# A change to a kernel

A Trainium2 kernel in raw Bass. Each change is traced through the code before it is run; then its result is given, and at the end why.

## The inputs

The reference program's inputs, by name, type and shape:

~~~text
L0_attn_x: float32 [1, 2048, 128]
L0_attn_W_q: float32 [128, 1024]
L0_attn_W_k: float32 [128, 1024]
L0_attn_W_v: float32 [128, 1024]
L0_attn_W_o: float32 [1024, 128]
L0_ffn_router_w: float32 [8, 128]
L0_ffn_expert_bias: float32 [8]
L0_ffn_w1: float32 [8, 256, 128]
L0_ffn_w3: float32 [8, 256, 128]
L0_ffn_w2: float32 [8, 128, 256]
L0_ffn_sw1: float32 [2, 256, 128]
L0_ffn_sw3: float32 [2, 256, 128]
L0_ffn_sw2: float32 [2, 128, 256]
L1_attn_A_log: float32 [128, 16]
L1_attn_W_delta: float32 [128, 128]
L1_attn_W_B: float32 [128, 16]
L1_attn_W_C: float32 [128, 16]
L1_attn_ln_gamma: float32 [128]
L1_attn_ln_beta: float32 [128]
L1_attn_W_ctx: float32 [128, 128]
L1_attn_context_scale: float32 []
L1_attn_W_imp: float32 [128, 128]
L1_ffn_Wr: float32 [128, 8]
L1_ffn_W1: float32 [8, 128, 512]
L1_ffn_b1: float32 [8, 512]
L1_ffn_W2: float32 [8, 512, 128]
L1_ffn_b2: float32 [8, 128]
~~~

## The kernel

This version passes the check below. Parts that the changes do not touch are left out, as marked.

~~~python
from contextlib import ExitStack
import concourse.bass as bass
from concourse import mybir
P = 128
D = 128
T = 2048
NT = T // P
GT = 4
G = GT * P
NG = NT // GT
H, DK = 16, 64
NP = H // 2
E0, NSH, HID = 8, 2, 256
NS = 16
LAG = 3
RS = 4
E1, FF = 8, 512
NF = FF // P
# ... lines 19 to 37 left out
    first = [j for j in mine if j in STAGE1]
# ... lines 39 to 44 left out
class Steps:
    def __init__(self, eng, sem, base=0):
        self.eng, self.sem, self.base, self.n = eng, sem, base, 0
    def mark(self, ins):
        ins.then_inc(self.sem, 1)
        self.n += 1
    def wait(self):
        self.eng.wait_ge(self.sem, self.base + self.n)
def sandwich(nc, a, out):
    with ExitStack() as ctx:
        def sb(name, shape, dt=F32):
            return ctx.enter_context(nc.sbuf_tensor(name, shape, dt))
        def sem(name):
            return ctx.enter_context(nc.semaphore(name))
        bank = [ctx.enter_context(nc.psum_tensor(f"bank{i}", [P, G], F32)) for i in range(8)]
        ident = sb("ident", [P, P])
# ... lines 61 to 65 left out
        ones = sb("ones", [P, P])
        x = sb("x", [P, NT, D])
        xn = sb("xn", [P, NT, D])
        xT = sb("xT", [P, T])
# ... lines 70 to 74 left out
        r_mv = sb("r_mv", [P, GT, 2])
        r_var = sb("r_var", [P, GT])
        r_rstd = sb("r_rstd", [P, GT])
        r_val = sb("r_val", [P, GT, D])
        r_new = sb("r_new", [P, GT, D])
# ... lines 80 to 86 left out
        Wo = sb("Wo", [P, NP, D])
        Wk_hi, Wk_lo, Wv_hi, Wv_lo = [sb(n, [P, H * DK], F32R) for n in ("Wk_hi", "Wk_lo", "Wv_hi", "Wv_lo")]
        xt_hi, xt_lo = sb("xt_hi", [P, P], F32R), sb("xt_lo", [P, P], F32R)
        w1T = sb("w1T", [P, E0 + NSH, HID])
        w3T = sb("w3T", [P, E0 + NSH, HID])
        w2T = sb("w2T", [P, E0 + NSH, 2, D])
        routerT = sb("routerT", [P, E0])
        bias = sb("bias", [P, NT, E0])
# ... lines 95 to 101 left out
        W_delta = sb("W_delta", [P, D])
        W_BC3 = sb("W_BC3", [P, 96])
        W_ctx = sb("W_ctx", [P, D])
# ... lines 105 to 116 left out
        bc = sb("bc", [96, T], BF16)
        bc_mid = sb("bc_mid", [96, G], BF16)
        bc_rest = r_val[0:96].rearrange("p k d -> p (k d)")
# ... lines 120 to 122 left out
        b1s = sb("b1s", [P, 2, NF])
        b2s = sb("b2s", [1, 2 * D])
        pooled = sb("pooled", [P, 2])
        pool_part = sb("pool_part", [P, NG])
        lg = sb("lg", [1, 8])
        top8 = sb("top8", [1, 8])
        idx8 = sb("idx8", [1, 8], U32)
# ... lines 130 to 135 stand in the diff
        def part(n):
            at[0] += n
            assert at[0] <= ARENA
            return arena[:, at[0] - n:at[0]]
        xt = [part(P) for _ in range(2)]
        q_pad = [part(NP * 2 * P).rearrange("p (n r t) -> p n r t", n=NP, r=2) for _ in range(2)]
        v_tok = [part(H * DK) for _ in range(2)]
        k_T = part(NP * P)
        k_tok = part(H * DK)
        a_T = part(H * P)
        w_T = part(NP * P)
        w_tok = part(H * DK)
        b_T = part(H * P)
        o_T = part(NP * P)
        q_T = [part(NP * P) for _ in range(2)]
        S_sb, C_sb = [part(NP * P).rearrange("p (n c) -> p n c", n=NP) for _ in range(2)]
        attention_only.close()
        mixture_only = ExitStack()
        def mx(name, shape, dt=F32):
            return mixture_only.enter_context(nc.sbuf_tensor(name, shape, dt))
        w1_hi, w3_hi, w1_lo, w3_lo = [mx(n, [P, E0 + NSH, HID], F32R) for n in ("w1_hi", "w3_hi", "w1_lo", "w3_lo")]
        xT_hi, xT_lo = mx("xT_hi", [P, T], F32R), mx("xT_lo", [P, T], F32R)
# ... lines 158 to 165 stand in the diff
        at[0] = 0
        delta, dx, y_T = [part(T) for _ in range(3)]
        drive = part(RS * G).rearrange("p (b t) -> p b t", b=RS)
        c_sb = part(RS * G).rearrange("p (b t) -> p b t", b=RS)
        hs = part(RS * G).rearrange("p (b t) -> p b t", b=RS)
        hc = part(RS * G).rearrange("p (b t) -> p b t", b=RS)
        soft = [hc[:, g, :] for g in range(NG - 1)] + [z_all[:, 0:G]]
        y_n, z_T, ctx_v = [arena[:, i * 2 * G:(i + 1) * 2 * G].rearrange("p (b t) -> p b t", b=2)
# ... lines 174 to 186 stand in the diff
        wo_in = sem("wo_in")
        moe_in = sem("moe_in")
        ssm_in = sem("ssm_in")
        wr_in = sem("wr_in")
# ... lines 191 to 196 left out
        xT_ready = sem("xT_ready")
# ... lines 198 to 259 left out
        dexp_ready = sem("dexp_ready")
        wrow_ready = sem("wrow_ready")
        w1_in = [sem(f"w1_in{k}") for k in range(2)]
        w2_in = [sem(f"w2_in{k}") for k in range(2)]
# ... lines 264 to 279 stand in the diff
        @block.sync
        def _(sp):
            def load_x(g):
                sp.dma_start(x[:, GT * g:GT * g + GT, :], x_dram[:, GT * g:GT * g + GT, :]).then_inc(x_in[g], 16)
            load_x(0)
            sp.dma_start(ident[:], a["ident"]).then_inc(ident_in, 16)
# ... lines 286 to 293 left out
            sp.dma_start(bias[:], a["bias"]).then_inc(moe_in, 16)
# ... lines 295 to 314 left out
            for k in range(2):
                sp.dma_start(b2s[0:1, k * D:(k + 1) * D], a["b2"][bass.ds(e[k], 1), :]).then_inc(b2_in, 16)
# ... lines 317 to 319 left out
            for k in range(2):
                sp.dma_start(w2s[:, k, :], a["W2"][bass.ds(e[k], 1)].rearrange("a p f -> p (a f)")).then_inc(w2_in[k], 16)
            for g in range(NG):
                sp.wait_ge(x_final, g + 1)
# ... lines 324 to 326 left out
        def _(pool):
            pool.memset(neg_half[:], -0.5).then_inc(const_set, 1)
            pool.memset(q_pad[0][:], 0.0).then_inc(pad_zeroed, 1)
            pool.memset(q_pad[1][:], 0.0).then_inc(pad_zeroed, 1)
            pool.memset(S_sb[:], 0.0).then_inc(pad_zeroed, 1)
            pool.memset(C_sb[:], 0.0).then_inc(pad_zeroed, 1)
# ... lines 333 to 341 stand in the diff
                pool.wait_ge(n_var_ready, g + 1)
                pool.tensor_tensor(n_rstd[:, t], n_var[:, t], neg_half[:, 0:GT], ALU.pow).then_inc(n_rstd_ready, 1)
            def result_rstd(n, cols):
                pool.wait_ge(r_var_ready, n + 1)
                pool.tensor_tensor(r_rstd[:, 0:cols], r_var[:, 0:cols], neg_half[:, 0:cols],
                                   ALU.pow).then_inc(r_rstd_ready, 1)
            def next_rstd(n, cols):
                pool.wait_ge(m_var_ready, n + 1)
                pool.tensor_tensor(m_rstd[:, 0:cols], m_var[:, 0:cols], neg_half[:, 0:cols],
                                   ALU.pow).then_inc(m_rstd_ready, 1)
            with pool.Fori(0, NT) as t:
                result_rstd(t, 1)
                next_rstd(t, 1)
            def lower_part(e):
                pool.wait_ge(w_hi_ready, e + 1)
                for full, hi, lo in ((w1T, w1_hi, w1_lo), (w3T, w3_hi, w3_lo)):
                    ins = pool.tensor_tensor(lo[:, e, :], full[:, e, :], hi[:, e, :].bitcast(F32), ALU.subtract)
                ins.then_inc(w_split_ready, 1)
            for e in range(E0 + NSH):
# ... lines 361 to 364 left out
            with pool.Fori(0, NG) as g:
                result_rstd(g + NT, GT)
                next_rstd(g + NT, GT)
            def delta_x(g):
                pool.wait_ge(delta_ready, g + 1)
                pool.tensor_tensor(dx[:, g * G:(g + 1) * G], delta[:, g * G:(g + 1) * G], xT[:, g * G:(g + 1) * G],
                                   ALU.mult).then_inc(dx_ready, 1)
            for g in range(NG - 1):
                delta_x(g)
            def state_group(g):
                for n in range(NS):
# ... lines 376 to 378 left out
                    if not (isinstance(step, int) and step < RS):
                        pool.wait_ge(yacc_done, step - (RS - 1))
                    pool.tensor_tensor(hc[:, n % RS, :], hs[:, n % RS, :], c_sb[:, n % RS, :],
                                       ALU.mult).then_inc(hc_done, 1)
                    if isinstance(g, int) and n == 2 * RS:
                        delta_x(NG - 1)
            state_group(0)
            with pool.Fori(1, NG) as g:
                state_group(g)
            for i in range(NG + 2):
# ... lines 389 to 392 left out
                    pool.wait_ge(m_var_ready, NT + NG + i - 1)
                    pool.tensor_tensor(t_rstd[:, i - 2, :], m_var[:], neg_half[:, 0:GT], ALU.pow).then_inc(m_rstd_ready, 1)
                if 1 <= i <= NG:
# ... lines 396 to 403 stand in the diff
                for g in groups:
                    n = NG * layer + g
                    if layer == 0:
# ... lines 407 to 409 left out
                    if n >= 2:
                        pe.wait_ge(xT_ready, n - 1)
                    for k in range(GT):
                        last = pe.transpose(bank[6 + g % 2][:, k * P:(k + 1) * P], xn[:, GT * g + k, :], ident[:])
# ... lines 414 to 420 left out
            def attention_slot(s, odd, first=False, last=False, inter=True):
                now, old = odd, 1 - odd
                def bank_free(job):
                    n = use_of(s, job)
                    if not (isinstance(n, int) and n == 1):
# ... lines 426 to 430 left out
                def w_job(w):
# ... lines 432 to 443 left out
                    for i in range(4):
                        p = 4 * w + i
                        for r in range(2):
                            h = 2 * p + r
                            ins = pe.matmul(b[DK * r:DK * r + DK, i * P:(i + 1) * P], k_tok[:, h * DK:(h + 1) * DK],
                                            a_T[:, h * P:(h + 1) * P], start=(i == 0), stop=not inter,
                                            skip_group_check=True)
                    if inter:
                        for i in range(4):
                            p = 4 * w + i
                            ins = pe.matmul(b[:, i * P:(i + 1) * P], S_sb[:, p, :], q_T[old][:, p * P:(p + 1) * P],
                                            start=False, stop=True, skip_group_check=True)
# ... lines 456 to 471 left out
                def wide_projection(job, w_hi, w_lo):
                    bank_free(job)
                    b = bank[bank_of(job)]
                    cols = slice(G * int(job[-1]), G * int(job[-1]) + G)
# ... lines 476 to 489 left out
                if not first:
                    w_job(0)
                    w_job(1)
                    if not last:
                        if not inter:
                            pe.wait_ge(xT_ready, NG)
# ... lines 496 to 528 left out
                if not first:
                    for n in range(2):
# ... lines 531 to 547 left out
                        if inter:
                            for i in range(4):
                                p = 4 * n + i
                                ins = pe.matmul(b[:, i * P:(i + 1) * P], C_sb[:, p, :],
                                                q_T[old][:, p * P:(p + 1) * P], start=False, stop=True,
                                                skip_group_check=True)
# ... lines 554 to 581 left out
            def logits(g):
                pe.wait_ge(xT_ready, NG + g + 1)
# ... lines 584 to 590 left out
            def expert_out(g, e):
# ... lines 592 to 598 left out
                for k in range(GT):
                    for m in range(2):
                        ins = pe.matmul(b[:, k * P:(k + 1) * P], hid[:, e % 2, m, k * P:(k + 1) * P],
                                        w2T[:, e, m, :], start=(k == 0 and m == 0 and e <= E0), stop=(m == 1),
                                        skip_group_check=True)
# ... lines 604 to 609 left out
            def state_projections(g):
                pe.wait_ge(xT_ready, g + (2 * NG + 1))
                cols = xT[:, g * G:(g + 1) * G] if isinstance(g, int) else xT[:, bass.ds(g * G, G)]
                pe.matmul(bank[6][:], W_delta[:], cols, start=True, stop=True).then_inc(z_filled, 1)
                pe.matmul(bank[7][0:96, :], W_BC3[:], cols, start=True, stop=True).then_inc(bc_filled, 1)
            def expert_group(g):
                first = isinstance(g, int)
                for e in range(E0 + NSH):
                    for m in range(2):
# ... lines 619 to 627 left out
                        x_hi, x_lo = xT_hi[:, bass.ds(g * G, G)], xT_lo[:, bass.ds(g * G, G)]
# ... lines 629 to 647 left out
            def y_sum(g, n):
# ... lines 649 to 651 left out
                pe.matmul(bank[5][:], ident[:], hc[:, n % RS, :], start=(n == 0), stop=(n == NS - 1),
                          skip_group_check=True).then_inc(yacc_done, 1)
            def state_group(g):
                first = isinstance(g, int)
                for n in range(NS):
# ... lines 657 to 666 left out
                    elif not (first and n < 3 * RS):
                        pe.wait_ge(drive_done, step - (RS - 1))
# ... lines 669 to 674 left out
                    if n >= LAG:
                        y_sum(g, n - LAG)
                    elif not first:
                        y_sum(g - 1, NS - LAG + n)
# ... lines 679 to 681 left out
            with pe.Fori(1, NG) as g:
                state_group(g)
            for n in range(NS - LAG, NS):
                y_sum(NG - 1, n)
            def tail_in(g):
# ... lines 687 to 689 left out
                for k in range(GT):
                    ins = pe.transpose(bank[g % 2][:, k * P:(k + 1) * P], y_T[:, g * G + k * P:g * G + (k + 1) * P],
                                       ident[:])
# ... lines 693 to 695 left out
            for i in range(NG + 2):
                if i < NG:
# ... lines 698 to 700 left out
                    for k in range(GT):
                        ins = pe.transpose(bank[2 + i % 2][:, k * P:(k + 1) * P], y_n[:, i % 2, k * P:(k + 1) * P],
                                           ident[:])
# ... lines 704 to 706 left out
                if i >= 2:
                    o = i - 2
                    pe.wait_ge(xn_ready, 2 * NG + o + 1)
                    if o >= 2:
                        pe.wait_ge(xT_ready, 3 * NG + o - 1)
                    for k in range(GT):
                        ins = pe.transpose(bank[4 + o % 2][:, k * P:(k + 1) * P], xn[:, GT * o + k, :], ident[:])
# ... lines 714 to 721 left out
                    ins.then_inc(ctx_filled, 1)
            pe.wait_ge(wr_in, 16)
            pe.wait_ge(pooled_ready, 1)
            pe.matmul(bank[0][0:1, 0:E1], pooled[:, 1:2], Wr[:], start=True, stop=True).then_inc(lg_filled, 1)
# ... lines 726 to 756 stand in the diff
                for g in groups:
                    act.wait_ge(xT_filled, NG * layer + g + 1)
                    act.activation(xT[:, g * G:(g + 1) * G], bank[6 + g % 2][:], ACT.Copy).then_inc(xT_ready, 1)
            input_copies(0, [0])
            def tile_input(s, odd):
                act.wait_ge(xT_ready, 1 if isinstance(s, int) and s < GT else NG)
                act.activation(xt[odd], xT[:, s * P:(s + 1) * P] if isinstance(s, int) else xT[:, bass.ds(s * P, P)],
                               ACT.Copy).then_inc(xt_ready, 1)
            def attention_slot(s, odd, first=False, last=False):
# ... lines 766 to 769 left out
                def copy_padded(job):
                    act.wait_ge(filled[bank_of(job)], use_of(s, job))
                    p = slice(4 * int(job[-1]), 4 * int(job[-1]) + 4)
                    act.activation(q_T[now][:, p.start * P:p.stop * P], bank[bank_of(job)][:], ACT.Copy)
                    for r in range(2):
                        half = slice(DK * r, DK * r + DK)
# ... lines 776 to 789 left out
                if not last:
                    copy("v0", v_tok[now][:, 0:G])
                    copy("v1", v_tok[now][:, G:2 * G])
                    if not (isinstance(s, int) and s == NT - 1):
# ... lines 794 to 804 left out
            with act.Fori(0, (NT - 2) // 2 - 1) as i:
# ... lines 806 to 812 left out
            def next_copy(g):
# ... lines 814 to 816 left out
                act.activation(dst, bank[6][:], ACT.Copy).then_inc(xT_ready, 1)
# ... lines 818 to 833 left out
            def softplus_terms(groups, source):
# ... lines 835 to 840 left out
                for n, g in enumerate(groups):
                    act.wait_ge(z_step, base + len(groups) + n + 1)
                    act.activation(soft[g], soft[g], ACT.Ln, bias=1.0).then_inc(zlog_ready, 1)
# ... lines 844 to 857 left out
            def state_group(g):
                first = isinstance(g, int)
                for n in range(NS):
# ... lines 861 to 868 left out
                    if not (first and n < RS):
                        act.wait_ge(hc_done, step - (RS - 1))
                    act.activation(c_sb[:, n % RS, :], bank[2][:], ACT.Copy).then_inc(C_copied_out, 1)
# ... lines 872 to 875 left out
                    if not (first and n < 2):
                        o = (n - 2) % NS
                        act.activation(state[:, o:o + 1], hs[:, o % RS, G - 1:G], ACT.Copy).then_inc(state_saved, 1)
                    if n == LAG and not first:
                        y_copy(g - 1)
                    if n == LAG and first:
# ... lines 882 to 885 left out
            with act.Fori(1, NG) as g:
                state_group(g)
            y_copy(NG - 1)
            def normed(dst, src, scale, bias):
                for k in range(GT):
                    ins = act.activation(dst(k), src(k), ACT.Identity, scale=scale[:, k:k + 1], bias=bias[:, k:k + 1])
                return ins
            for i in range(NG + 3):
# ... lines 894 to 910 left out
                if i < NG:
# ... lines 912 to 914 left out
                    act.activation(z_T[:, i % 2, :], bank[2 + i % 2][:], ACT.Identity, scale=gamma[:, 0:1],
                                   bias=beta[:, 0:1]).then_inc(zT_ready, 1)
                if i >= 3:
                    o = i - 3
                    if i == NG + 2:
                        act.preload_act_table(ACT.Gelu)
                    act.wait_ge(xT_filled, 3 * NG + o + 1)
# ... lines 922 to 933 stand in the diff
            def normalise(g):
                dve.wait_ge(n_rstd_ready, g + 1)
                for k in range(GT):
                    t = GT * g + k
                    ins = dve.tensor_scalar(xn[:, t, :], x[:, t, :], n_mv[:, t, 0:1], n_rstd[:, t:t + 1],
                                            ALU.subtract, ALU.mult)
                ins.then_inc(xn_ready, 1)
            def weight_split(w, hi, lo, done):
                kv_steps.mark(dve.tensor_copy(hi[:], w[:]))
                kv_steps.wait()
                dve.tensor_tensor(lo[:], w[:], hi[:].bitcast(F32), ALU.subtract).then_inc(done, 1)
            def tile_split(t):
                cols = xT[:, t * P:(t + 1) * P] if isinstance(t, int) else xT[:, bass.ds(t * P, P)]
                dve.tensor_copy(xt_hi[:], cols).then_inc(xt_step, 1)
                dve.wait_ge(xt_step, t + 1)
                dve.tensor_tensor(xt_lo[:], cols, xt_hi[:].bitcast(F32), ALU.subtract).then_inc(xt_split_ready, 1)
            kv_steps = Steps(dve, kv_step)
            for g in range(NG):
# ... lines 952 to 954 left out
                n_steps.mark(ins)
                n_steps.wait()
                for k in range(GT):
                    ins = dve.bn_aggr(n_mv[:, GT * g + k, :], n_stats[:, GT * g + k, :])
                n_steps.mark(ins)
                n_steps.wait()
                dve.tensor_scalar(n_var[:, GT * g:GT * g + GT], n_mv[:, GT * g:GT * g + GT, 1],
                                  EPS, None, ALU.add).then_inc(n_var_ready, 1)
                if g != 1:
                    normalise(max(g - 1, 0))
                if g == 0:
                    dve.wait_ge(wk_in, 16)
                    weight_split(Wk, Wk_hi, Wk_lo, Wk_split_ready)
                    dve.wait_ge(xT_ready, 1)
# ... lines 969 to 972 left out
            def row_stats(steps, srcs, stats, mv, var, var_ready):
# ... lines 974 to 976 left out
                steps.mark(ins)
                steps.wait()
# ... lines 979 to 981 left out
                steps.mark(ins)
                steps.wait()
                dve.tensor_scalar(var[:, 0:k_all], mv[:, 0:k_all, 1], EPS, None, ALU.add).then_inc(var_ready, 1)
            def scaled(dsts, srcs, mv, rstd):
                for k, (dst, src) in enumerate(zip(dsts, srcs)):
                    ins = dve.tensor_scalar(dst, src, mv[:, k, 0:1], rstd[:, k:k + 1], ALU.subtract, ALU.mult)
                return ins
            def result_stats(steps, srcs):
                row_stats(steps, srcs, r_stats, r_mv, r_var, r_var_ready)
# ... lines 991 to 994 left out
            def attention_slot(s, first=False, last=False):
# ... lines 996 to 1020 left out
                if not first:
                    y = bank[bank_of("y")][:, 0:D]
                    dve.wait_ge(filled[bank_of("y")], use_of(s, "y"))
                    steps = Steps(dve, y_step, (s - 1) * 5)
# ... lines 1025 to 1031 left out
                    steps.wait()
# ... lines 1033 to 1036 left out
                    scaled([row_n], [r_new[:, 0, :]], m_mv, m_rstd).then_inc(xn_row_ready, 1)
# ... lines 1038 to 1050 left out
            def split_x(g):
                cols = slice(g * G, (g + 1) * G)
                x_steps.mark(dve.tensor_copy(xT_hi[:, cols], xT[:, cols]))
                x_steps.wait()
# ... lines 1055 to 1057 left out
            dve.wait_ge(xT_ready, 2 * NG)
            route = Steps(dve, route_step)
            def step(ins):
                route.mark(ins)
                route.wait()
            def wide(v):
                return v.unsqueeze(2).to_broadcast([P, NT, E0])
            def route_choice(c):
# ... lines 1066 to 1077 left out
                else:
                    dve.tensor_tensor(gate[:, 0, :], top[:, 1, :], top[:, 0, :], ALU.subtract).then_inc(gate_dif, 1)
# ... lines 1080 to 1087 left out
            def new_rows(steps, g, srcs, n_result):
# ... lines 1089 to 1091 left out
                steps.wait()
                steps.mark(dve.tensor_tensor(r_new[:], rows, r_val[:], ALU.add))
                steps.wait()
# ... lines 1095 to 1119 left out
            def split_bc(g):
                cols = slice(g * G, (g + 1) * G) if isinstance(g, int) else bass.ds(g * G, G)
# ... lines 1122 to 1125 left out
                head.wait()
                head.mark(dve.tensor_tensor(bc_rest, bank[7][0:96, :], bc[:, cols], ALU.subtract))
                head.wait()
                head.mark(dve.tensor_copy(bc_mid[:], bc_rest))
                head.wait()
                dve.memset(wait_slot_v[:, 1:2], 0.0)
                dve.tensor_copy(bc[32:64, cols], bc_mid[32:64, :])
                dve.tensor_tensor(bc[64:96, cols], bc_rest[64:96, :], bc_mid[64:96, :],
                                  ALU.subtract).then_inc(bc_ready, 1)
            def delta_of(g, z):
                cols = slice(g * G, (g + 1) * G)
                dve.wait_ge(zlog_ready, g + 1)
                dve.scalar_tensor_tensor(out=delta[:, cols], in0=z, scalar=0.0, in1=soft[g],
                                         op0=ALU.max, op1=ALU.add).then_inc(delta_ready, 1)
            def expert_group(g):
                first = isinstance(g, int)
                steps = None if first else Steps(dve, moe_step, (g - 1) * 6)
                for e in range(E0 + NSH):
# ... lines 1144 to 1161 left out
                    if not first:
# ... lines 1163 to 1173 left out
                        elif e == 9:
# ... lines 1175 to 1179 left out
            with dve.Fori(1, NG) as g:
                expert_group(g)
            last_steps = Steps(dve, moe_step, (NG - 1) * 6)
            add_expert(NG - 1, E0 + NSH - 1)
            dve.wait_ge(acc_done, NG * (E0 + 1))
            result_stats(last_steps, moe_rows)
# ... lines 1186 to 1190 left out
            dve.tensor_scalar(negA[:], expA[:], -1.0, None, ALU.mult).then_inc(negA_ready, 1)
# ... lines 1192 to 1194 left out
            def state_group(g):
                first = isinstance(g, int)
                def drive_n(n):
# ... lines 1198 to 1200 left out
                    two = first and n < 2 * RS
                    if not (first and n < RS):
                        dve.wait_ge(scan_done, g * NS + n - (RS - 1))
                    dve.tensor_tensor(drive[:, n % RS, :], dx[:, bass.ds(g * G, G)],
                                      bank[B_bank[n % 2 if two else n % RS]][:], ALU.mult).then_inc(drive_done, 1)
                drive_n(0)
                for n in range(NS):
# ... lines 1208 to 1212 left out
                    if not (first and n < RS):
                        dve.wait_ge(state_saved, step - (RS - 1))
                        dve.wait_ge(hc_done, step - (RS - 1))
                    dve.tensor_tensor_scan(hs[:, n % RS, :], bank[3 + n % 2][:], drive[:, n % RS, :],
                                           state[:, n:n + 1], ALU.mult, ALU.add).then_inc(scan_done, 1)
                    if first and n == RS:
                        split_bc(NG - 1)
                    if first and n == RS + 1:
                        delta_of(NG - 1, bank[6][:])
            state_group(0)
            with dve.Fori(1, NG) as g:
                state_group(g)
            tail = Steps(dve, tail_step)
            def ctx_rows(g):
# ... lines 1227 to 1232 stand in the diff
            for i in range(NG + 2):
                if i < NG:
                    dve.wait_ge(ytok_filled, i + 1)
                    row_stats(tail, y_rows(i), y_stats, y_mv, y_var, y_var_ready)
                if i >= 2:
# ... lines 1238 to 1240 left out
                    ins = scaled([r_val[:, k, :] for k in range(GT)], ctx_rows(o), r_mv, r_rstd)
                    ins.then_inc(r_scaled, 1)
                    dve.wait_ge(r_scaled, o + 1)
                    tail.mark(dve.tensor_tensor(rows, rows, r_val[:], ALU.add))
                    tail.wait()
                    row_stats(tail, [rows[:, k, :] for k in range(GT)], m_stats, m_mv, m_var, m_var_ready)
                if i < NG:
                    dve.wait_ge(y_rstd_ready, i + 1)
                    bias_of(y_bias[:, i, :], y_mv, y_rstd[:, i, :]).then_inc(y_bias_ready, 1)
# ... lines 1250 to 1255 stand in the diff
            dve.wait_ge(xT_ready, 4 * NG)
            pick_steps = Steps(dve, pick_step)
            def pick_do(ins):
                pick_steps.mark(ins)
                pick_steps.wait()
            pick_do(dve.tensor_reduce(pooled[:, 0:1], pool_part[:], AX.X, ALU.add))
            dve.tensor_scalar(pooled[:, 1:2], pooled[:, 0:1], 1.0 / T, None, ALU.mult).then_inc(pooled_ready, 1)
            dve.wait_ge(lg_filled, 1)
            pick_do(dve.tensor_copy(lg[:], bank[0][0:1, 0:E1]))
            pick_do(dve.max(top8[:], lg[:]))
            dve.max_index(idx8[:], top8[:], lg[:]).then_inc(idx_ready, 1)
            dve.tensor_tensor(dif[:, 0:1], top8[:, 1:2], top8[:, 0:1], ALU.subtract).then_inc(dif_ready, 1)
            dve.wait_ge(dexp_ready, 1)
# ... lines 1269 to 1281 stand in the diff
                w1s_steps.mark(dve.tensor_copy(w1s_hi[:, k, :], w1s[:, k, :]))
                w1s_steps.wait()
                dve.tensor_tensor(w1s_lo[:, k, :], w1s[:, k, :], w1s_hi[:, k, :].bitcast(F32), ALU.subtract)\
# ... lines 1285 to 1315 stand in the diff
    import concourse.bacc as bacc
    from concourse.bass_utils import run_bass_kernel_spmd as run
    i = {k: np.asarray(v) for k, v in inputs.items()}
    later = np.triu(np.ones((P, P), np.float32))
# ... lines 1320 to 1323 left out
    arrays = {
        "x": i["L0_attn_x"].reshape(T, D),
        "ident": np.eye(P, dtype=np.float32),
        "mask": np.tile(later, (1, GT)),
        "W_q": i["L0_attn_W_q"], "W_k": i["L0_attn_W_k"], "W_v": i["L0_attn_W_v"], "W_o": i["L0_attn_W_o"],
        "routerT": i["L0_ffn_router_w"].T,
        "bias": np.broadcast_to(i["L0_ffn_expert_bias"], (P, NT, E0)),
# ... lines 1331 to 1333 left out
        "w2T": i["L0_ffn_w2"].reshape(E0, D, 2, P).transpose(3, 0, 2, 1),
        "sw2T": i["L0_ffn_sw2"].reshape(NSH, D, 2, P).transpose(3, 0, 2, 1),
# ... lines 1336 to 1338 left out
        "gamma": i["L1_attn_ln_gamma"].reshape(D, 1), "beta": i["L1_attn_ln_beta"].reshape(D, 1),
        "ctx_scale": np.broadcast_to(i["L1_attn_context_scale"].reshape(1, 1), (P, 1)),
        "Wr": i["L1_ffn_Wr"], "W1": i["L1_ffn_W1"],
        "b1": i["L1_ffn_b1"].reshape(E1, NF, P).transpose(0, 2, 1),
        "W2": i["L1_ffn_W2"].reshape(E1, NF, P, D).transpose(0, 2, 1, 3).reshape(E1, P, NF * D),
# ... lines 1344 to 1349 left out
    out = nc.dram_tensor("out_dram", (1, T, D), F32, kind="ExternalOutput").ap()
# ... lines 1351 to 1353 left out
~~~

## The check

Each version is built for the chip and then run in the instruction-level simulator with its race detector on. The run must end, and the outputs must be finite and agree with the reference within bounds. A version can fail by a data race, a semaphore race, a deadlock, NaN or inf, wrong values, a read of memory that it has not written, or a refusal by the build. The simulator fills memory that was never written with NaN and refuses most reads of bytes that still belong to an earlier tile.

## Change 1, to the kernel above

~~~diff
--- before.py
+++ after.py
@@ -130,6 +130,7 @@
         dif = sb("dif", [1, 4])
         wrow = sb("wrow", [1, 2])
         wts = sb("wts", [P, 2])
+        b2c = sb("b2c", [P, 1])
         attention_only = ExitStack()
         arena = attention_only.enter_context(nc.sbuf_tensor("arena", [P, ARENA], F32))
         at = [0]
@@ -158,8 +159,13 @@
         hid = mx("hid", [P, 2, 2, G])
         moe_out = mx("moe_out", [P, GT, D])
         mixture_only.close()
-        w1s_hi = w3_lo[:, 2:6, :].rearrange("p (k e) h -> p k (e h)", k=2)
-        w1s_lo = w3_lo[:, 6:10, :].rearrange("p (k e) h -> p k (e h)", k=2)
+        def halves(t):
+            flat = t[:].rearrange("p e h -> p (e h)")
+            return [flat[:, n * 2 * FF:(n + 1) * 2 * FF].rearrange("p (k f) -> p k f", k=2) for n in range(2)]
+        w1s_hi, w1s_lo = halves(w1_hi)
+        w2w_hi, w2w_lo = halves(w3_hi)
+        hg_hi, hg_lo = [[t[:].rearrange("p e h -> p (e h)")[:, n * G:(n + 1) * G] for n in range(RS)]
+                        for t in (w1_lo, w3_lo)]
         sil = xn[:, GT:3 * GT, :].rearrange("p (m k) d -> p m (k d)", m=2)
         acc = xn[:, 3 * GT:, :]
         arena = sb("arena_late", [P, ARENA])
@@ -174,13 +180,12 @@
                            for i in range(3)]
         B_bank = (0, 1, 6, 7)
         delta_g = part(G)
-        at[0] = 0
+        at[0] = 4 * (E0 + NSH) * HID + 2 * T
         w1s = part(2 * FF).rearrange("p (k f) -> p k f", k=2)
         w2s = part(2 * FF).rearrange("p (k d) -> p k d", k=2)
-        w2w = part(2 * FF).rearrange("p (v d) -> p v d", v=2 * NF)
-        hg = [part(G) for _ in range(2 * NF)]
-        b2c = part(G).rearrange("p (k d) -> p k d", k=GT)
-        f_val = part(G).rearrange("p (k d) -> p k d", k=GT)
+        w2w = part(2 * FF).rearrange("p (k d) -> p k d", k=2)
+        hg = [part(G) for _ in range(RS)]
+        out_T = part(G)
         x_in = [sem(f"x_in{g}") for g in range(NG)]
         ident_in, mask_in = sem("ident_in"), sem("mask_in")
         wq_in, wk_in, wv_in = sem("wq_in"), sem("wk_in"), sem("wv_in")
@@ -264,16 +269,26 @@
         b1_in, b2_in = sem("b1_in"), sem("b2_in")
         xf_step, xf_split_ready = sem("xf_step"), sem("xf_split_ready")
         w1s_step, w1s_split_ready = sem("w1s_step"), sem("w1s_split_ready")
-        w2w_ready = sem("w2w_ready")
+        w2w_step, w2w_split_ready = sem("w2w_step"), sem("w2w_split_ready")
         wb_filled = sem("wb_filled")
         wb_ready = sem("wb_ready")
         hf_filled = sem("hf_filled")
         gelu_done = sem("gelu_done")
         yv_done = sem("yv_done")
-        fv_ready = sem("fv_ready")
+        hg_hi_ready = sem("hg_hi_ready")
+        hg_lo_pool, hg_lo_dve = sem("hg_lo_pool"), sem("hg_lo_dve")
+        out_T_ready, out_filled, out_drained = sem("out_T_ready"), sem("out_filled"), sem("out_drained")
         ff_step = sem("ff_step")
         x_final = sem("x_final")
         out_done = sem("out_done")
+        NV = 2 * NF
+        def wait_hidden_split(eng, g, v):
+            if v < 0:
+                g, v = g - 1, v + NV
+            if v % RS == RS - 1:
+                eng.wait_ge(hg_lo_dve, g * (NV // RS) + (v // RS + 1))
+            else:
+                eng.wait_ge(hg_lo_pool, g * (NV - NV // RS) + (v - v // RS + 1))
         block = ctx.enter_context(nc.Block())
         x_dram = a["x"].rearrange("(t p) d -> p t d", p=P)
         out_dram = out.rearrange("a (t p) d -> p (a t) d", p=P)
@@ -333,9 +348,6 @@
             pool.memset(euler[:], EULER).then_inc(const_set, 1)
             pool.memset(ones[:], 1.0).then_inc(const_set, 1)
             pool.memset(state[:], 0.0).then_inc(state_zeroed, 1)
-            pool.memset(pooled[:], 0.0).then_inc(yv_done, 2 * NF)
-            pool.memset(wrow[:], 0.0).then_inc(gelu_done, 4)
-            pool.memset(lg[:], 0.0).then_inc(fv_ready, 1)
             pool.wait_ge(const_set, 3)
             for g in range(NG):
                 t = slice(GT * g, GT * g + GT)
@@ -396,8 +408,18 @@
                     result_rstd(NT + NG + i - 1, GT)
             pool.wait_ge(dif_ready, 1)
             pool.tensor_tensor(dif[:, 1:2], euler[0:1, 0:1], dif[:, 0:1], ALU.pow).then_inc(dexp_ready, 1)
-            with pool.Fori(0, NG) as g:
-                result_rstd(g + (NT + 2 * NG), GT)
+            def hidden_group(g):
+                for v in range(NV):
+                    if v == 6 and not isinstance(g, int):
+                        result_rstd(g + (NT + 2 * NG - 1), GT)
+                    if v % RS != RS - 1:
+                        pool.wait_ge(hg_hi_ready, g * NV + (v + 1))
+                        pool.tensor_tensor(hg_lo[v % RS], hg[v % RS], hg_hi[v % RS].bitcast(F32),
+                                           ALU.subtract).then_inc(hg_lo_pool, 1)
+            hidden_group(0)
+            with pool.Fori(1, NG) as g:
+                hidden_group(g)
+            result_rstd(NT + 3 * NG - 1, GT)
         @block.tensor
         def _(pe):
             def input_transposes(layer, groups, after=None):
@@ -726,31 +748,55 @@
             pe.wait_ge(wrow_ready, 1)
             pe.wait_ge(b2_in, 32)
             pe.matmul(bank[5][:, 0:2], ones[0:1, :], wrow[:], start=True, stop=True)
-            pe.matmul(bank[5][:, P:3 * P], ones[0:1, :], b2s[:], start=True, stop=True).then_inc(wb_filled, 1)
+            for k in range(2):
+                ins = pe.matmul(bank[5][:, 2:3], b2s[:, k * D:(k + 1) * D], wrow[:, k:k + 1], start=(k == 0),
+                                stop=(k == 1), skip_group_check=True)
+            ins.then_inc(wb_filled, 1)
             pe.wait_ge(xf_split_ready, NG)
-            with pe.Fori(0, NG) as g:
-                def out_part(v):
-                    pe.wait_ge(w2w_ready, v // NF + 1)
-                    pe.wait_ge(gelu_done, g * (2 * NF) + (v + 4) + 1)
-                    if v == 0:
-                        pe.wait_ge(fv_ready, g + 1)
-                    for k in range(GT):
-                        ins = pe.matmul(bank[4][:, k * P:(k + 1) * P], hg[v][:, k * P:(k + 1) * P], w2w[:, v, :],
-                                        start=(v == 0 and k == 0), stop=(v == 2 * NF - 1), skip_group_check=True)
-                    ins.then_inc(yv_done, 1)
-                for v in range(2 * NF):
-                    pe.wait_ge(gelu_done, g * (2 * NF) + v + 1)
+            def out_part(g, v):
+                pe.wait_ge(w2w_split_ready, v // NF + 1)
+                wait_hidden_split(pe, g, v)
+                if v == 0 and not isinstance(g, int):
+                    pe.wait_ge(out_T_ready, g)
+                w = v // NF, slice((v % NF) * D, (v % NF + 1) * D)
+                pe.matmul(bank[4][:], w2w_hi[:, w[0], w[1]], hg_hi[v % RS], start=(v == 0), stop=False,
+                          skip_group_check=True)
+                pe.matmul(bank[4][:], w2w_hi[:, w[0], w[1]], hg_lo[v % RS], start=False, stop=False,
+                          skip_group_check=True)
+                pe.matmul(bank[4][:], w2w_lo[:, w[0], w[1]], hg_hi[v % RS], start=False, stop=(v == NV - 1),
+                          skip_group_check=True).then_inc(yv_done, 1)
+            def out_turn(g):
+                pe.wait_ge(out_T_ready, g + 1)
+                if not (isinstance(g, int) and g == 0):
+                    pe.wait_ge(out_drained, g)
+                for k in range(GT):
+                    ins = pe.transpose(bank[6][:, k * P:(k + 1) * P], out_T[:, k * P:(k + 1) * P], ident[:])
+                ins.then_inc(out_filled, 1)
+            def hidden_group(g, before):
+                first = before is None
+                for v in range(NV):
+                    if not (first and v < RS):
+                        pe.wait_ge(gelu_done, g * NV + (v - RS + 1))
                     pe.wait_ge(w1s_split_ready, v // NF + 1)
                     w = v // NF, slice((v % NF) * P, (v % NF + 1) * P)
                     x_hi, x_lo = xT_hi[:, bass.ds(g * G, G)], xT_lo[:, bass.ds(g * G, G)]
-                    pe.matmul(bank[v % 4][:], w1s_hi[:, w[0], w[1]], x_hi, start=True, stop=False)
-                    pe.matmul(bank[v % 4][:], w1s_hi[:, w[0], w[1]], x_lo, start=False, stop=False)
-                    pe.matmul(bank[v % 4][:], w1s_lo[:, w[0], w[1]], x_hi, start=False,
+                    pe.matmul(bank[v % RS][:], w1s_hi[:, w[0], w[1]], x_hi, start=True, stop=False)
+                    pe.matmul(bank[v % RS][:], w1s_hi[:, w[0], w[1]], x_lo, start=False, stop=False)
+                    pe.matmul(bank[v % RS][:], w1s_lo[:, w[0], w[1]], x_hi, start=False,
                               stop=True).then_inc(hf_filled, 1)
-                    if v >= 2:
-                        out_part(v - 2)
-                out_part(2 * NF - 2)
-                out_part(2 * NF - 1)
+                    if v >= LAG:
+                        out_part(g, v - LAG)
+                    elif not first:
+                        out_part(before, v - LAG + NV)
+                    if v == LAG + 1 and not first:
+                        out_turn(before)
+            hidden_group(0, None)
+            hidden_group(1, 0)
+            with pe.Fori(2, NG) as g:
+                hidden_group(g, g - 1)
+            for v in range(NV - LAG, NV):
+                out_part(NG - 1, v)
+            out_turn(NG - 1)
         @block.scalar
         def _(act):
             def input_copies(layer, groups):
@@ -922,12 +968,26 @@
                     act.activation(xT[:, o * G:(o + 1) * G], bank[4 + o % 2][:], ACT.Copy,
                                    accum_out=pool_part[:, o:o + 1]).then_inc(xT_ready, 1)
             act.wait_ge(b1_in, 32)
-            with act.Fori(0, NG) as g:
-                for v in range(2 * NF):
-                    act.wait_ge(hf_filled, g * (2 * NF) + (v + 1))
-                    act.wait_ge(yv_done, g * (2 * NF) + v + 1)
-                    act.activation(hg[v], bank[v % 4][:], ACT.Gelu,
+            def result_copy(g):
+                act.wait_ge(yv_done, g * NV + NV)
+                if not (isinstance(g, int) and g == 0):
+                    act.wait_ge(out_filled, g)
+                act.activation(out_T, bank[4][:], ACT.Identity, bias=b2c[:, 0:1]).then_inc(out_T_ready, 1)
+            def hidden_group(g, before):
+                for v in range(NV):
+                    if v == LAG and before is not None:
+                        result_copy(before)
+                    act.wait_ge(hf_filled, g * NV + (v + 1))
+                    if not (before is None and v < RS):
+                        wait_hidden_split(act, g, v - RS)
+                    act.activation(hg[v % RS], bank[v % RS][:], ACT.Gelu,
                                    bias=b1s[:, v // NF, v % NF:v % NF + 1]).then_inc(gelu_done, 1)
+            hidden_group(0, None)
+            act.wait_ge(wb_ready, 1)
+            hidden_group(1, 0)
+            with act.Fori(2, NG) as g:
+                hidden_group(g, g - 1)
+            result_copy(NG - 1)
         @block.vector
         def _(dve):
             n_steps = Steps(dve, n_step)
@@ -1227,6 +1287,14 @@
                 return [ctx_v[:, g % 2, k * P:(k + 1) * P] for k in range(GT)]
             def y_rows(g):
                 return [bank[g % 2][:, k * P:(k + 1) * P] for k in range(GT)]
+            xf_steps = Steps(dve, xf_step)
+            def split_tokens(g):
+                cols = slice(g * G, (g + 1) * G)
+                dve.wait_ge(xT_ready, 3 * NG + g + 1)
+                xf_steps.mark(dve.tensor_copy(xT_hi[:, cols], xT[:, cols]))
+                xf_steps.wait()
+                dve.tensor_tensor(xT_lo[:, cols], xT[:, cols], xT_hi[:, cols].bitcast(F32), ALU.subtract)\
+                   .then_inc(xf_split_ready, 1)
             def bias_of(out, mv, rstd):
                 return dve.scalar_tensor_tensor(out=out, in0=mv[:, :, 0], scalar=-1.0, in1=rstd,
                                                 op0=ALU.mult, op1=ALU.mult)
@@ -1250,6 +1318,9 @@
                 if i >= 2:
                     dve.wait_ge(m_rstd_ready, NT + NG + o + 1)
                     bias_of(t_bias[:, o, :], m_mv, t_rstd[:, o, :]).then_inc(t_bias_ready, 1)
+                if i == NG + 1:
+                    for g in range(NG - 1):
+                        split_tokens(g)
                 if 1 <= i <= NG:
                     dve.wait_ge(ctx_drained, i)
                     result_stats(tail, ctx_rows(i - 1))
@@ -1269,13 +1340,7 @@
             pick_do(dve.tensor_scalar(dif[:, 2:3], dif[:, 1:2], 1.0, None, ALU.add))
             pick_do(dve.reciprocal(wrow[:, 0:1], dif[:, 2:3]))
             dve.tensor_tensor(wrow[:, 1:2], dif[:, 1:2], wrow[:, 0:1], ALU.mult).then_inc(wrow_ready, 1)
-            xf_steps = Steps(dve, xf_step)
-            for g in range(NG):
-                cols = slice(g * G, (g + 1) * G)
-                xf_steps.mark(dve.tensor_copy(xT_hi[:, cols], xT[:, cols]))
-                xf_steps.wait()
-                dve.tensor_tensor(xT_lo[:, cols], xT[:, cols], xT_hi[:, cols].bitcast(F32), ALU.subtract)\
-                   .then_inc(xf_split_ready, 1)
+            split_tokens(NG - 1)
             w1s_steps = Steps(dve, w1s_step)
             for k in range(2):
                 dve.wait_ge(w1_in[k], 16)
@@ -1285,31 +1350,46 @@
                    .then_inc(w1s_split_ready, 1)
             dve.wait_ge(wb_filled, 1)
             pick_do(dve.tensor_copy(wts[:], bank[5][:, 0:2]))
+            dve.tensor_copy(b2c[:], bank[5][:, 2:3]).then_inc(wb_ready, 1)
+            w2w_steps = Steps(dve, w2w_step)
             for k in range(2):
                 dve.wait_ge(w2_in[k], 16)
-                dve.tensor_scalar(w2w[:, NF * k:NF * k + NF, :].rearrange("p v d -> p (v d)"), w2s[:, k, :],
-                                  wts[:, k:k + 1], None, ALU.mult).then_inc(w2w_ready, 1)
-            pick_do(dve.tensor_scalar(b2c[:, 0, :], bank[5][:, P:2 * P], wts[:, 0:1], None, ALU.mult))
-            pick_do(dve.scalar_tensor_tensor(out=b2c[:, 0, :], in0=bank[5][:, 2 * P:3 * P], scalar=wts[:, 1:2],
-                                             in1=b2c[:, 0, :], op0=ALU.mult, op1=ALU.add))
-            for k in range(1, GT):
-                ins = dve.tensor_copy(b2c[:, k, :], b2c[:, 0, :])
-            ins.then_inc(wb_ready, 1)
-            dve.wait_ge(wb_ready, 1)
-            with dve.Fori(0, NG) as g:
-                dve.wait_ge(yv_done, g * (2 * NF) + (4 * NF - 1) + 1)
-                dve.tensor_tensor(f_val, bank[4][:].rearrange("p (k d) -> p k d", k=GT), b2c, ALU.add)\
-                   .then_inc(fv_ready, 1)
-                dve.wait_ge(fv_ready, g + 1 + 1)
-                steps = Steps(dve, ff_step, g * 3)
-                f_rows = [f_val[:, k, :] for k in range(GT)]
-                result_stats(steps, f_rows)
+                w2w_steps.mark(dve.tensor_scalar(w2w[:, k, :], w2s[:, k, :], wts[:, k:k + 1], None, ALU.mult))
+                w2w_steps.wait()
+                w2w_steps.mark(dve.tensor_copy(w2w_hi[:, k, :], w2w[:, k, :]))
+                w2w_steps.wait()
+                dve.tensor_tensor(w2w_lo[:, k, :], w2w[:, k, :], w2w_hi[:, k, :].bitcast(F32), ALU.subtract)\
+                   .then_inc(w2w_split_ready, 1)
+            out_rows = [bank[6][:, k * P:(k + 1) * P] for k in range(GT)]
+            def final_stats(g, steps):
+                dve.wait_ge(out_filled, g + 1)
+                result_stats(steps, out_rows)
+            def final_rows(g):
                 dve.wait_ge(r_rstd_ready, g + (NT + 2 * NG + 1))
-                steps.mark(scaled([r_val[:, k, :] for k in range(GT)], f_rows, r_mv, r_rstd))
-                steps.wait()
+                scaled([r_val[:, k, :] for k in range(GT)], out_rows, r_mv, r_rstd).then_inc(out_drained, 1)
+                dve.wait_ge(out_drained, g + 1)
                 rows = x[:, bass.ds(g * GT, GT), :]
                 dve.tensor_tensor(rows, rows, r_val[:], ALU.add).then_inc(x_final, 1)
-                dve.wait_ge(x_final, g + 1)
+            def hidden_group(g, before):
+                for v in range(NV):
+                    dve.wait_ge(gelu_done, g * NV + (v + 1))
+                    if not (before is None and v < RS):
+                        dve.wait_ge(yv_done, g * NV + (v - RS + 1))
+                    dve.tensor_copy(hg_hi[v % RS], hg[v % RS]).then_inc(hg_hi_ready, 1)
+                    if v % RS == RS - 1:
+                        dve.wait_ge(hg_hi_ready, g * NV + (v + 1))
+                        dve.tensor_tensor(hg_lo[v % RS], hg[v % RS], hg_hi[v % RS].bitcast(F32),
+                                          ALU.subtract).then_inc(hg_lo_dve, 1)
+                    if before is not None and v == 5:
+                        final_stats(before, Steps(dve, ff_step, before * 2))
+                    if before is not None and v == 7:
+                        final_rows(before)
+            hidden_group(0, None)
+            hidden_group(1, 0)
+            with dve.Fori(2, NG) as g:
+                hidden_group(g, g - 1)
+            final_stats(NG - 1, Steps(dve, ff_step, (NG - 1) * 2))
+            final_rows(NG - 1)
 def kernel(**inputs):
     import ml_dtypes
     import numpy as np
~~~

### Trace

1. Hunks in order.
   - `b2c` becomes an SBUF `[P, 1]` tensor.
   - `w1s_hi/lo`, `w2w_hi/lo`, `hg_hi` and `hg_lo` become views of `w1_hi`, `w3_hi`, `w1_lo` and `w3_lo`.
   - The late arena parts start at 14336 words: `w1s`, `w2s`, `w2w`, four `hg` slots and `out_T`.
   - Semaphores: `w2w_ready` and `fv_ready` go. `w2w_step`, `w2w_split_ready`, `hg_hi_ready`, `hg_lo_pool`, `hg_lo_dve`, `out_T_ready`, `out_filled` and `out_drained` come. `wait_hidden_split` is new.
   - Pool loses three priming memsets and gains `hidden_group`.
   - PE: the b2 sum goes to bank 5 column 2, `out_part` to bank 4 (transposed), `out_turn` to bank 6, hidden matmuls to banks 0 to 3.
   - ACT gains `result_copy` and a ring over `hg`.
   - DVE gains `split_tokens`, part of it inside the tail loop, then the w2w split, `hg_hi` copies, every fourth low part and the final rows.

2. Arena words. The mixture tensors lie at w1_hi 0–2560, w3_hi 2560–5120, w1_lo 5120–7680, w3_lo 7680–10240, xT_hi 10240–12288, xT_lo 12288–14336. The constant is 4·10·256 + 2·2048 = 14336, so the new parts begin just past xT_lo. They end at 14336 + 1024·3 + 2048 + 512 = 19968. The attention parts sum to 19712, so `assert at[0] <= ARENA` holds only if ARENA is at least 19968. The line that sets ARENA is left out, so this stays unresolved.

3. Do the views overlap live data? `w1s_hi` and `w1s_lo` cover words 0–2048 (`y_n`, `z_T`). `w2w_hi` covers 2560–3584, which meets `ctx_v`. All are written after `dve.wait_ge(xT_ready, 4 * NG)`, the end of the tail chain through which those tiles were consumed. `hg_hi` and `hg_lo` come later still. These close.

4. `split_tokens(0..2)` at DVE i = 5 writes `xT_hi/xT_lo` over `hs` and `hc`. DVE has already passed `ytok_filled` 4, which follows the last `y_sum`, the `y_copy` and the y_T transposes, so both rings have been consumed. For deadlock: it waits for `xT_ready` 13, 14, 15. ACT makes these at its i = 3, 4, 5 from `xT_filled` up to 15, which PE gives at its i = 4. `t_bias_ready` for o = 3 is issued by DVE before the split, and `1 <= i <= NG` is false at i = 5. No printed wait closes a cycle; ACT's lines 894 to 910 are left out.

5. Removed memsets. `const_set` still receives three increments. `pooled[:, 1:2]`, both `wrow` columns and all 8 of `lg` are written before being read. The primed counts on `yv_done`, `gelu_done` and `fv_ready` go together with their old waits.

6. b2 sum. lhsT `[1,128]` with rhs `[1,1]` gives `[128,1]` in column 2. The k = 0 `start=True` clears bits but not data, as the Trainium skill's PSUM page states, so columns 0 and 1 keep their values. k = 1 adds to column 2. ACT waits for `wb_ready` before using `b2c`.

7. Low-part counts. Pool: v = 0,1,2,4,5,6 give 1..6 through `v - v // RS + 1`. DVE: v = 3, 7 give 1, 2. Per group these are 6 and 2, matching `NV - NV // RS` and `NV // RS`. For v = -4 with g = 1 the helper turns to g = 0, v = 4 and waits for pool 4. Correct.

8. Ring reuse. ACT overwrites `hg[v % 4]` after the low part of v-4, which itself follows the high copy. DVE overwrites `hg_hi` after `yv_done` g·8+v-3, meaning `out_part(v-4)` is complete. Pool writes `hg_lo` after `hg_hi_ready`, so it inherits that order. PE reuses bank v%4 after `gelu_done` g·8+v-3. For g = 1, v = 0 that is 5, the gelu of v = 4. Closed.

9. Bank 4 reuse between token groups. Readers and writers:
   - ACT: `act.activation(out_T, bank[4][:], ACT.Identity, ...)` in `result_copy(before)`, at v = LAG = 3, after `yv_done >= 8` for group 0.
   - PE: `out_part(g, 0)` with `start=True`, guarded by `if v == 0 and not isinstance(g, int): pe.wait_ge(out_T_ready, g)`.
   In `hidden_group(0, None)` g is the int 0 and nothing has to be protected. In the loop from 2, g is a register value and the wait asks for 2, 3. `hidden_group(1, 0)` passes the int 1, so the wait is not emitted there. Does another wait cover it?

10. PE by hand in group 1. v = 0, 1, 2 run `out_part(0, 5)`, `(0, 6)`, `(0, 7)`, so `yv_done` reaches 8. v = 3 waits `gelu_done >= 8`, the last gelu of group 0, runs its matmuls into bank 3, then calls `out_part(1, 0)`. That waits `w2w_split_ready >= 1` (passed) and `wait_hidden_split(pe, 1, 0)`, which is `hg_lo_pool >= 7`.

11. What does `hg_lo_pool` 7 imply? Pool's low part of (1, 0) needs `hg_hi_ready >= 9`. DVE's copy needs `gelu_done >= 9` and `yv_done >= 5`. Gelu 9 is ACT at group 1, v = 0. ACT's order is gelu 9, 10, 11, then `result_copy(0)`, then gelu 12. So gelu 9 precedes the read of bank 4 and says nothing of its completion. The first PE wait that covers the read is `pe.wait_ge(out_T_ready, g + 1)` in `out_turn(0)`, reached at v = 4, after `out_part(1, 0)` and `out_part(1, 1)`.

12. Hence `result_copy(0)` reads all 512 columns of bank 4 while the first matmul of `out_part(1, 0)` may write the same columns. Both depend on `out_part(0, 7)`, and neither on the other. Three hidden matmuls stand between on PE, which may give ACT enough time, but elapsed time is not an order. The Trainium skill's PSUM page calls for semaphore guards by bank and quadrant, because the hardware neither arbitrates nor stalls.

13. Remaining places. `out_turn(1)` waits `out_drained` 1 before bank 6 is rewritten. `result_copy(1)` waits `out_filled` 1 before `out_T` is rewritten. Pool's `result_rstd` for g = 1 uses NT + 2·NG and comes after its v = 5 work, while DVE's v = 5 `final_stats` needs only `out_turn` at PE v = 4. DVE v = 6 does not need Pool's v = 6. `final_rows` at v = 7 then finds the rstd. Does `r_val` get rewritten early? Only by a later DVE instruction, a group afterwards, behind the `ff_step` waits of the next `final_stats`, which cover the add that reads it. No cycle appears. W2 slice `(v % NF) * D` with K = hidden and M = D gives the transposed output, and `b2c` is a bias per output channel, so the arithmetic is right.

14. Weighing. The missing order on bank 4 in `hidden_group(1, 0)` is present on every schedule and needs no unseen line. ARENA is the only competing point, a build refusal if it is below 19968, and is unverified. Stale sums would be secondary, since timing may well keep the values right. The forecast is a data race between PE's write and ACT's read of bank 4.

Verdict before the run: it fails with a data race (chance of passing: 6 in 100).

### Result

The version failed with a data race.

~~~text
PsumBankConflict: PSUM bank conflict (core 0): Activation READ(bank4) and the earlier PE WRITE(bank4) both use PSUM bank 4, partitions 0-31, and nothing orders them: the earlier instruction is PE instruction #3387 and engine Activation is only synchronized with PE instructions through #3381.
Prior Instruction I-2375 :  PE Matmult out=[dt.float32@bank4_set:[[512, 128], [1, 512]]] in=[dt.float32r@w1_lo_set:[[2560, 128], [1, 512]], dt.float32r@w3_hi_set+1024:[[2560, 128], [1, 128]]] start_tensor_calc=False stop_tensor_calc=False tile_size=(128, 128) tile_position=(0, 0)  update:S[yv_done]++1
Current Instruction I-3462 : ACT Activation wait:S[yv_done]>=8 out=[dt.float32@arena_late_set+19456:[[20480, 128], [1, 512]]] in=[dt.float32@bank4_set:[[512, 128], [1, 512]], dt.float32@b2c_set:[[1, 128], [1, 1]], 1, 0] func=ActivationFunctionType.Identity  update:S[out_T_ready]++1
~~~

## Trying a fix

Steps 9 to 12 found this fault. The message's PE write reads `w1_lo` and `w3_hi+1024`: the third matmul of `out_part(1, 0)`. Its ACT read, waiting for `yv_done` 8, is `result_copy(0)`. Only the skipped `out_T_ready` 1 wait is missing; other printed reuse guards cover group 1.

~~~diff
--- before.py
+++ after.py
@@ -757,5 +757,5 @@
                 pe.wait_ge(w2w_split_ready, v // NF + 1)
                 wait_hidden_split(pe, g, v)
-                if v == 0 and not isinstance(g, int):
+                if v == 0 and not (isinstance(g, int) and g == 0):
                     pe.wait_ge(out_T_ready, g)
                 w = v // NF, slice((v % NF) * D, (v % NF + 1) * D)
~~~

PE now waits for `out_T_ready` 1 before its first bank 4 write of group 1. That cannot deadlock: `result_copy(0)` needs `yv_done` 8 and gelus 9 to 11, all fed by PE before v = 3. Loop counts and space are unchanged; the message's pitch of 20480 also settles ARENA. The remaining risk is a later fault, in the final rows or numerics, that this stop hid. Chance of passing: 90 in 100.

The patched version passed the check.

The pass confirms the cause and closes the forecast's worry about final rows and numerics within the check's bounds; the patched version was not run on a chip. The patch cures the fault: one wait is added, for group 1, and no part of the change is lost. It gives up the overlap of `result_copy(0)` with `out_part(1, 0)`, which bank 4 cannot allow. The wait could also stand in PE's `hidden_group`, before `out_part(g, v - LAG)` at v = LAG.

## Why change 1 failed

The deciding rule is in the Trainium skill's PSUM page: two engines that use one bank and quadrant must be ordered by a semaphore. Before the change, PE waited for `fv_ready` in every group, with a Pool memset priming the first. By that page a chip neither arbitrates nor stalls, so an overlap raises an error and mostly corrupts the read, and a `start=True` write that lands before the read replaces the result. How often either would happen on a chip was not tried.

The trace in hindsight. The forecast was right. Steps 9 to 12 decided it, and they hold.

Step 2 left ARENA open, since its line is not printed. The row length that the message prints for `arena_late` leaves room for the end at 19968. Step 4 left ACT's unseen lines open; the patched version keeps those lines and passes, so no deadlock arises there in the simulator. Step 14 named no second fault beyond the ARENA doubt, and the run of the patched version shows none.

To carry over. When a loop is peeled into Python-int trips and a Fori, check each `isinstance(g, int)` guard against every peeled trip: group 1 already needs the wait that protects a buffer reused from group 0, here PSUM bank 4.
